# A change to a kernel

A Trainium2 kernel in raw Bass for eight cores. Each change is traced through the code before it is run; then its result is given, and at the end why.

## The inputs

From the reference program:

~~~python
kernel_name = 'mk_macaron_d1_jaxref_r4_b54d39'
_drawn_inputs = setup_inputs
def setup_inputs(seed: int=0):
    np.random.seed(seed)
    _w = jnp.asarray
    def _L0_attn_setup():
        import jax, jax.numpy as jnp
        import numpy as np
        D_MODEL = 256
        NUM_HEADS = 16
        D_K = D_MODEL // NUM_HEADS
        THETA = 10000.0
        NEG_INF = -1000000000.0
        def _rope(x, positions):
            half = D_K // 2
            inv_freq = 1.0 / THETA ** (jnp.arange(0, D_K, 2, dtype=jnp.float32) / D_K)
            angles = positions.astype(jnp.float32)[:, None] * inv_freq
            cos, sin = (jnp.cos(angles), jnp.sin(angles))
            xe = x[..., 0::2]
            xo = x[..., 1::2]
            re = xe * cos - xo * sin
            ro = xe * sin + xo * cos
            return jnp.stack([re, ro], axis=-1).reshape(x.shape).astype(x.dtype)
        key = jax.random.key(seed)
        ks = jax.random.split(key, 5)
        sigma = np.sqrt(2.0 / (D_MODEL + D_MODEL))
        x = jax.random.normal(ks[0], (2, 512, D_MODEL), dtype=jnp.float32)
        mk = lambda k: (sigma * jax.random.normal(k, (D_MODEL, D_MODEL))).astype(jnp.float32)
        return {'x': x, 'Wq': mk(ks[1]), 'bq': jnp.zeros((D_MODEL,), jnp.float32), 'Wk': mk(ks[2]), 'bk': jnp.zeros((D_MODEL,), jnp.float32), 'Wv': mk(ks[3]), 'bv': jnp.zeros((D_MODEL,), jnp.float32), 'Wo': mk(ks[4]), 'bo': jnp.zeros((D_MODEL,), jnp.float32), 'token_positions': jnp.arange(512, dtype=jnp.int64) if jax.config.jax_enable_x64 else jnp.arange(512, dtype=jnp.int32)}
    _L0_attn_in = _L0_attn_setup()
    def _L0_ffn_setup():
        import jax, jax.numpy as jnp
        import numpy as np
        TOP_K = 2
        key = jax.random.key(seed)
        k1, k2, k3 = jax.random.split(key, 3)
        B, S, H, E = (4, 512, 256, 8)
        hidden_states = jax.random.normal(k1, (B, S, H), dtype=jnp.float32)
        Wg = jax.random.normal(k2, (H, E), dtype=jnp.float32) * H ** (-0.5)
        We = jax.random.normal(k3, (E, H, H), dtype=jnp.float32) * H ** (-0.5)
        be = jnp.zeros((E, H), dtype=jnp.float32)
        return {'hidden_states': hidden_states, 'Wg': Wg, 'We': We, 'be': be}
    _L0_ffn_in = _L0_ffn_setup()
    _d = {'L0_attn_x': _L0_attn_in['x'], 'L0_attn_Wq': _L0_attn_in['Wq'], 'L0_attn_bq': _L0_attn_in['bq'], 'L0_attn_Wk': _L0_attn_in['Wk'], 'L0_attn_bk': _L0_attn_in['bk'], 'L0_attn_Wv': _L0_attn_in['Wv'], 'L0_attn_bv': _L0_attn_in['bv'], 'L0_attn_Wo': _L0_attn_in['Wo'], 'L0_attn_bo': _L0_attn_in['bo'], 'L0_attn_token_positions': _L0_attn_in['token_positions'], 'L0_ffn_Wg': _L0_ffn_in['Wg'], 'L0_ffn_We': _L0_ffn_in['We'], 'L0_ffn_be': _L0_ffn_in['be']}
    _x0 = _d['L0_attn_x']
    _d['L0_attn_x'] = jax.random.normal(jax.random.fold_in(jax.random.key(seed), 1), (16, 1024, 256), dtype=_x0.dtype)
    del _x0
    return _d
def setup_inputs(seed=0):
    import zlib
    import numpy as np
    out = dict(_drawn_inputs(seed))
    spreads = {'L0_attn_bq': (0.0, 0.314),
     'L0_attn_bk': (0.0, 0.393),
     'L0_attn_bv': (0.0, 0.1),
     'L0_attn_bo': (0.0, 0.1),
     'L0_ffn_be': (0.0, 0.1)}
    factors = {}
    for name, (base, spread) in spreads.items():
        noise = np.random.default_rng([zlib.crc32(name.encode()), seed]).standard_normal(out[name].shape)
        drawn = base * np.exp(spread * noise) if base else spread * noise
        out[name] = jnp.asarray(drawn.astype(out[name].dtype))
    for name, factor in factors.items():
        out[name] = (out[name] * factor).astype(out[name].dtype)
    return out
~~~

## The kernel

This version passes the check below. Parts that the changes do not touch are left out, as marked.

~~~python
from contextlib import ExitStack
import numpy as np
import concourse.bass as bass
from concourse import mybir
F32 = mybir.dt.float32
FR = mybir.dt.float32r
U32 = mybir.dt.uint32
ALU = mybir.AluOpType
ACT = mybir.ActivationFunctionType
P = 128
CORES = 8
BATCHES = 16
B, S, D = BATCHES // CORES, 1024, 256
H, DK, E = 16, 16, 8
KC = D // P
UNIT = 512
TILES = UNIT // P
# ... lines 18 to 35 left out
class Chain:
    def __init__(self, eng, sem):
        self.eng, self.sem, self.k = eng, sem, 0
    def done(self, ins):
        ins.then_inc(self.sem, 1)
        self.k += 1
    def wait(self):
        self.eng.wait_ge(self.sem, self.k)
# ... lines 44 to 51 left out
def rows(ap, unit):
    return ap[:, bass.ds(unit * TILES, TILES), :]
def exists(unit):
    return 0 <= unit < UNITS
# ... lines 56 to 107 left out
class Kernel:
    def __init__(self, nc, ctx, args):
# ... lines 110 to 114 left out
        self.x_v = tiled(self.x.rearrange("b s d -> (b s) d"))
# ... lines 116 to 122 left out
    def sem(self, name):
        return self.ctx.enter_context(self.nc.semaphore(name))
    def sems(self, tag, names):
        return State(**{n: self.sem(f"{n}_{tag}") for n in names.split()})
    def place(self):
# ... lines 128 to 136 left out
        m.We = [keep.take(f"We{k}", [P, KC, E * D], FR) for k in range(2)]
        m.Wg = [keep.take(f"Wg{k}", [P, KC, P], FR) for k in range(2)]
        m.be = keep.take("be", [P, TILES, D], FR)
        m.Wo = square(keep, "Wo")
        m.iota, m.nhalf = keep.take("iota", [P, E]), keep.take("nhalf", [P, TILES])
        m.iota_int = keep.take("iota_int", [P, E], mybir.dt.int32)
# ... lines 143 to 147 left out
        m.hot, m.G = keep.take("hot", [P, TILES, 2, E]), keep.take("G", [P, TILES, 2, E])
        m.gates = [keep.take(f"gates{h}", [P, TILES, E]) for h in range(2)]
        m.Gh, m.Gw = keep.take("Gh", [P, TILES, E], FR), keep.take("Gw", [P, TILES, 32])
# ... lines 151 to 163 left out
        m.rawE = at.take("rawE", [P, KC, E * D])
# ... lines 165 to 171 left out
        a.X = [token_tiles(at, f"Xa{h}") for h in range(2)]
# ... lines 173 to 184 left out
        c.X = [token_tiles(c0, f"Xc{h}") for h in range(2)]
# ... lines 186 to 203 left out
        m.rawg, m.rawb = start.take("rawg", [P, KC, E]), start.take("rawb", [E, D])
        m.be_parts = [start.take(f"be_part{k}", [E, D], FR) for k in range(2)]
# ... lines 206 to 214 left out
    def weights(self):
# ... lines 216 to 219 left out
        w.experts_loaded = [self.sem(f"experts_loaded{c}") for c in range(E // 2)]
# ... lines 221 to 229 left out
    def sp_load_experts(self, sp):
        for e in range(E):
            sp.dma_start(self.mem.rawE[:, :, e * D:(e + 1) * D],
                         self.We[e].rearrange("(k p) n -> p k n", p=P)).then_inc(self.w.experts_loaded[e // 2], 16)
    def pool_spread_bias(self, pool):
        m, w = self.mem, self.w
        pool.wait_ge(w.small_ready, 1)
        for i in range(TILES):
            for n, part in enumerate((0, 0, 1)):
                row = 32 * i + E * n
                pool.dma_start(m.be[row:row + E, i, :].bitcast(F32),
                               m.be_parts[part][:].bitcast(F32)).then_inc(w.bias_spread, 16)
    def pool_constants(self, pool):
        m, w = self.mem, self.w
        pool.memset(m.ident[:], 0.0).then_inc(w.made, 1)
        pool.wait_ge(w.made, 1)
        pool.affine_select(out=m.ident[:], in_=m.ident[:], compare_op=ALU.not_equal, fill=1.0,
                           base=0, pattern=[[-1, P]], channel_multiplier=1).then_inc(w.made, 1)
        pool.iota(m.iota_int[:], pattern=[[1, E]], base=0, channel_multiplier=0).then_inc(w.made, 1)
        pool.wait_ge(w.made, 3)
        pool.tensor_copy(m.iota[:], m.iota_int[:]).then_inc(w.made, 1)
        pool.memset(m.nhalf[:], -0.5).then_inc(w.made, 1)
        for zeros in (m.be, *m.Wg):
            pool.memset(zeros[:].bitcast(F32), 0.0).then_inc(w.made, 1)
        pool.wait_ge(w.made, 5)
    def pe_turn_square(self, pe, n):
        m, w = self.mem, self.w
        pe.wait_ge(w.squares_loaded, 16 * len(self.SQUARES))
        if n >= 2:
            pe.wait_ge(w.squares_ready, n - 1)
        for ki in range(KC):
            for ko in range(KC):
                ins = pe.transpose(self.a.psW[:, 2 + n % 2, ki * D + ko * P:ki * D + (ko + 1) * P],
                                   m.rawsq[:, n, ko, ki * P:(ki + 1) * P], m.ident[:])
        ins.then_inc(w.turned, 1)
    def square_parts(self, n):
        return (self.w.square[self.SQUARES[n]][k][:].rearrange("p k n -> p (k n)") for k in range(2))
    def act_square(self, act, n):
        w = self.w
        hi, lo = self.square_parts(n)
        act.wait_ge(w.turned, n + 1)
        act.activation(hi, self.a.psW[:, 2 + n % 2, :], ACT.Copy).then_inc(w.squares_hi, 1)
    def dve_square(self, dve, n):
        w = self.w
        hi, lo = self.square_parts(n)
        dve.wait_ge(w.squares_hi, n + 1)
        dve.tensor_tensor(lo, self.a.psW[:, 2 + n % 2, :], hi.bitcast(F32), ALU.subtract).then_inc(w.squares_ready, 1)
    def dve_small(self, dve):
        m, w = self.mem, self.w
        own = Chain(dve, w.own)
        def split(hi, lo, src):
            own.done(dve.tensor_copy(hi, src))
            own.wait()
            own.done(dve.tensor_tensor(lo, src, hi.bitcast(F32), ALU.subtract))
        dve.wait_ge(w.made, 8)
        dve.wait_ge(w.router_loaded, 16)
        split(m.Wg[0][:, :, 0:E], m.Wg[1][:, :, 0:E], m.rawg[:])
        dve.wait_ge(w.bias_loaded, 16)
# ... lines 288 to 302 stand in the diff
                              ALU.subtract).then_inc(w.experts_lo, 1)
    def layernorm_state(self, tag, n, xn):
        ln = self.sems(tag, "mv_ready rs_ready xn_ready")
        ln.st, ln.mv, (ln.ve, ln.nm, ln.rs, ln.nb) = self.mem.stats[n]
        ln.xn = xn
        return ln
    def dve_moments(self, dve, own, src, ln, i):
        own.done(dve.bn_stats(ln.st[:, i, :], src[:, i, :]))
    def dve_mv(self, dve, own, ln, n):
        own.wait()
        for i in range(TILES):
            own.done(dve.bn_aggr(ln.mv[:, i, :], ln.st[:, i, :]))
        own.wait()
        if n > 0:
            dve.wait_ge(ln.rs_ready, n)
        own.done(dve.tensor_scalar(ln.ve[:], ln.mv[:, :, 1], EPS, None, ALU.add))
        dve.tensor_scalar(ln.nm[:], ln.mv[:, :, 0], -1.0, None, ALU.mult).then_inc(ln.mv_ready, 1)
    def pool_rs(self, pool, ln, own, n):
        pool.wait_ge(ln.mv_ready, n + 1)
        if n > 0:
            pool.wait_ge(ln.xn_ready, 2 * n)
        own.done(pool.tensor_tensor(ln.rs[:], ln.ve[:], self.mem.nhalf[:], ALU.pow))
        own.wait()
        pool.tensor_tensor(ln.nb[:], ln.nm[:], ln.rs[:], ALU.mult).then_inc(ln.rs_ready, 1)
    def act_norm(self, act, ln, src, n):
        act.wait_ge(ln.rs_ready, n + 1)
        for i in range(TILES):
            ins = act.activation(ln.xn[:, i, :], src[:, i, :], ACT.Identity, scale=ln.rs[:, i:i + 1],
                                 bias=ln.nb[:, i:i + 1])
            if i % 2:
                ins.then_inc(ln.xn_ready, 1)
    def ffn_state(self, tag, mem, ps_experts, ps_work, names):
        s = self.sems(tag, names + " turned hi_ready lo_ready logitsT logitsT_out logits gap_ready e2_ready gates_ready "
                      "gates_turned gates_out bias_ready acc_set experts combined summed own pool_own")
        s.psE, s.psW = ps_experts, ps_work
        s.X, s.xT, s.odd, s.acc = mem.X, mem.xT, mem.odd, mem.acc
        s.ln = self.layernorm_state(tag, 0, mem.xn)
        return s
    def turn(self, pe, s, src, bank, pair, signal):
        for i in range(2):
            for k in range(KC):
                ins = pe.transpose(s.psW[:, bank, (k * 2 + i) * P:(k * 2 + i + 1) * P],
                                   src[:, 2 * pair + i, k * P:(k + 1) * P], self.mem.ident[:])
        ins.then_inc(signal, 1)
    def turned_view(self, s, bank):
        return s.psW[:, bank, :].rearrange("p (k n) -> p k n", k=KC)
    def three(self, pe, out, stationary, moving):
        n, total = 0, 3 * KC
        for k in range(KC):
            for a, b in ((0, 0), (0, 1), (1, 0)):
                ins = pe.matmul(out, stationary(a, k), moving(b, k), start=(n == 0), stop=(n == total - 1))
# ... lines 354 to 362 stand in the diff
                pe.wait_ge(s.combined, (tile - 1) * 4 + c + 1)
            self.three(pe, s.psE[:, c, :], lambda a, k: s.xT[u % 2][a][:, k, i * P:(i + 1) * P],
                       lambda a, k: m.We[a][:, k, c * 512:(c + 1) * 512]).then_inc(s.experts, 1)
    def pe_turn_unit(self, pe, s, v):
        for pair in range(2):
            pe.wait_ge(s.ln.xn_ready, 2 * v + pair + 1)
            if v > 0:
                pe.wait_ge(s.acc_set, 2 * v)
            self.turn(pe, s, s.ln.xn, pair, pair, s.turned)
    def act_hi(self, act, s, v):
        for pair in range(2):
            act.wait_ge(s.turned, 2 * v + pair + 1)
            act.activation(s.xT[v % 2][0][:, :, pair * 2 * P:(pair + 1) * 2 * P],
                           self.turned_view(s, pair), ACT.Copy).then_inc(s.hi_ready, 1)
    def dve_lo(self, dve, s, v):
        hi, lo = s.xT[v % 2]
        for pair in range(2):
            dve.wait_ge(s.hi_ready, 2 * v + pair + 1)
            a = slice(pair * 2 * P, (pair + 1) * 2 * P)
            dve.tensor_tensor(lo[:, :, a], self.turned_view(s, pair), hi[:, :, a].bitcast(F32),
                              ALU.subtract).then_inc(s.lo_ready, 1)
    def pe_router(self, pe, s, v):
        m = self.mem
        pe.wait_ge(s.hi_ready, 2 * v + 2)
        pe.wait_ge(s.lo_ready, 2 * v + 2)
        if v == 0:
            pe.wait_ge(self.w.small_ready, 1)
        self.three(pe, s.psW[:, 0, :], lambda a, k: m.Wg[a][:, k, :],
                   lambda a, k: s.xT[v % 2][a][:, k, :]).then_inc(s.logitsT, 1)
    def act_router(self, act, s, v):
        act.wait_ge(s.logitsT, v + 1)
        for i in range(TILES):
            ins = act.activation(self.mem.lT[32 * i:32 * i + 32, :], s.psW[0:32, 0, i * P:(i + 1) * P], ACT.Copy)
        ins.then_inc(s.logitsT_out, 1)
    def pe_logits(self, pe, s, v):
        pe.wait_ge(s.logitsT_out, v + 1)
        pe.transpose(s.psW[:, 1, 0:P], self.mem.lT[:], self.mem.ident[:]).then_inc(s.logits, 1)
    def dve_router(self, dve, s, own, v):
        m = self.mem
        dve.wait_ge(s.logits, v + 1)
        L = s.psW[:, 1, 0:P].rearrange("p (i n) -> p i n", i=TILES)
        for i in range(TILES):
            own.done(dve.max(m.m8[:, i, :], L[:, i, 0:E]))
        own.wait()
        for i in range(TILES):
            own.done(dve.max_index(m.i8[:, i, :], m.m8[:, i, :], L[:, i, 0:E]))
        dve.tensor_tensor(m.d[:], m.m8[:, :, 1], m.m8[:, :, 0], ALU.subtract).then_inc(s.gap_ready, 1)
        own.wait()
        own.done(dve.tensor_copy(m.top[:], m.i8[:, :, 0:2]))
        dve.wait_ge(s.e2_ready, v + 1)
        own.done(dve.tensor_scalar(m.den[:], m.e2[:], 2.0, 2.0, ALU.mult, ALU.add))
# ... lines 414 to 417 left out
        wide = [P, TILES, 2, E]
# ... lines 419 to 428 left out
        own.done(dve.tensor_copy(m.Gw[:, :, 0:E], m.Gh[:].bitcast(F32)))
        own.done(dve.tensor_copy(m.Gw[:, :, 2 * E:3 * E], m.Gh[:].bitcast(F32)))
        dve.tensor_tensor(m.Gw[:, :, E:2 * E], gates[:], m.Gh[:].bitcast(F32),
                          ALU.subtract).then_inc(s.gates_ready, 1)
    def act_gap(self, act, s, v):
        act.wait_ge(s.gap_ready, v + 1)
        act.activation(self.mem.e2[:], self.mem.d[:], ACT.Exp).then_inc(s.e2_ready, 1)
    def pe_gates(self, pe, s, v):
        pe.wait_ge(s.gates_ready, v + 1)
        pe.transpose(s.psW[:, 0, 0:P], self.mem.Gw[:].rearrange("p i c -> p (i c)"),
                     self.mem.ident[:]).then_inc(s.gates_turned, 1)
    def act_gates(self, act, s, v):
        act.wait_ge(s.gates_turned, v + 1)
        act.activation(self.mem.GT[:], s.psW[:, 0, 0:P], ACT.Copy).then_inc(s.gates_out, 1)
    def pe_bias(self, pe, s, v):
        m = self.mem
        pe.wait_ge(s.gates_out, v + 1)
        if v == 0:
            pe.wait_ge(self.w.bias_spread, 16 * 3 * TILES)
        for pair in range(2):
            pe.matmul(s.psW[:, 1 - pair, :], m.GT[:], m.be[:, 2 * pair:2 * pair + 2, :].rearrange(
                "p i n -> p (i n)"), start=True, stop=True).then_inc(s.bias_ready, 1)
    def dve_acc_set(self, dve, s, v):
        m = self.mem
        for pair in range(2):
            dve.wait_ge(s.bias_ready, 2 * v + pair + 1)
            t = slice(2 * pair, 2 * pair + 2)
            dve.tensor_tensor(s.acc[v % 2][:, t, :], s.psW[:, 1 - pair, :].rearrange("p (i n) -> p i n", i=2),
                              s.X[v % 2][:, t, :], ALU.add).then_inc(s.acc_set, 1)
    def dve_combine(self, dve, s, own, u, i, half):
        m = self.mem
        acc, odd, gates = s.acc[u % 2][:, i, :], s.odd[u % 2][:, i, :], m.gates[u % 2]
        tile = u * TILES + i
        if i == 0 and half == 0:
            dve.wait_ge(s.acc_set, 2 * u + 2)
        for c in (2 * half, 2 * half + 1):
            if c:
                own.wait()
            dve.wait_ge(s.experts, tile * 4 + c + 1)
            own.done(dve.scalar_tensor_tensor(out=acc, in0=s.psE[:, c, 0:D], scalar=gates[:, i, 2 * c:2 * c + 1],
                                              in1=acc, op0=ALU.mult, op1=ALU.add))
            gate = gates[:, i, 2 * c + 1:2 * c + 2]
            if c == 0:
                ins = dve.tensor_scalar(odd, s.psE[:, c, D:2 * D], gate, None, ALU.mult)
            else:
                dve.wait_ge(s.combined, tile * 4 + c)
                ins = dve.scalar_tensor_tensor(out=odd, in0=s.psE[:, c, D:2 * D], scalar=gate, in1=odd,
                                               op0=ALU.mult, op1=ALU.add)
            ins.then_inc(s.combined, 1)
    def pool_sum(self, pool, s, u, i):
        pool.wait_ge(s.combined, (u * TILES + i) * 4 + 4)
        acc = s.acc[u % 2][:, i, :]
        pool.tensor_tensor(acc, acc, s.odd[u % 2][:, i, :], ALU.add).then_inc(s.summed, 1)
    def phase_a(self):
        s = self.ffn_state("a", self.mem.a, self.mem.ps[0], self.mem.ps[1],
                           "consts turned2 hi2 lo2 qk_ready qk_out v_ready v_out rot_q rot_k qk_stored v_stored gw_zero")
        s.ln2 = self.layernorm_state("a2", 1, self.mem.xn2)
        s.x_loaded, s.x1_stored = ([self.sem(f"{n}{h}") for h in range(2)] for n in ("x_loaded", "x1_stored"))
        s.qk_hi, s.qk_lo = ([self.sem(f"{q}_{k}") for q in ("q", "k")] for k in ("hi", "lo"))
# ... lines 488 to 497 stand in the diff
        for t, bias in enumerate((self.bq, self.bk)):
            sp.dma_start(m.bqk[:, t, :], bias.rearrange("(p e) -> p e", e=2)).then_inc(s.consts, 16)
        sp.dma_start(m.bv[:], self.bv.partition_broadcast(P)).then_inc(s.consts, 16)
        sp.dma_start(m.bo[:], self.bo.partition_broadcast(P)).then_inc(s.consts, 16)
    CONSTS = 16 * 6
    def sp_store_qk(self, sp, p, t):
        m, s = self.mem, self.a
        at = bass.ds(p % 2 * UNIT, UNIT)
        dst = self.qs[p // 2, :, :, p % 2] if t == 0 else self.ks[p // 2, :, :, :, at]
        dst = dst.rearrange("t (e i) h n -> t e h i n", e=2)
        for e in range(2):
            for k in range(2):
                sp.wait_ge((s.qk_hi, s.qk_lo)[k][t], 2 * p + e + 1)
                sp.dma_start(dst[k, e], m.parts[t][e][k][:].bitcast(F32)).then_inc(s.qk_stored, 16)
    def sp_store_v(self, sp, p):
        sp.wait_ge(self.a.v_out, 2 * p + 2)
        sp.dma_start(rows(self.v_v, p), self.mem.V[:]).then_inc(self.a.v_stored, 16)
    def sp_wait_projected(self, sp, p):
        sp.wait_ge(self.a.qk_stored, 128 * p + 128)
        sp.wait_ge(self.a.v_stored, 16 * p + 16)
    def sp_step_a(self, sp, u):
        m, s = self.mem, self.a
        if exists(u - 1):
            for t in range(2):
                self.sp_store_qk(sp, u - 1, t)
            self.sp_store_v(sp, u - 1)
            self.sp_wait_projected(sp, u - 1)
        if u == 2:
            self.sp_load_qk(sp, 0)
            self.sp_load_v(sp, 0)
        if exists(u):
            sp.wait_ge(s.summed, TILES * u + TILES)
            sp.dma_start(rows(self.x1_v, u), s.acc[u % 2][:]).then_inc(s.x1_stored[u % 2], 16)
        v = u + 3
        if 2 <= v < UNITS:
            sp.wait_ge(s.acc_set, 2 * v - 2)
            sp.dma_start(s.X[v % 2][:], rows(self.x_v, v)).then_inc(s.x_loaded[v % 2], 16)
    def pe_tail(self, pe):
        m, s, w = self.mem, self.a, self.w
        def turn(p):
            for pair in range(2):
                pe.wait_ge(s.ln2.xn_ready, 2 * p + pair + 1)
                if p > 0:
                    pe.wait_ge(s.v_out, 2 * p - 1 + pair)
                self.turn(pe, s, s.ln2.xn, 2 + pair, pair, s.turned2)
        def project(p, t):
            if p == 0:
                pe.wait_ge(w.squares_ready, len(self.SQUARES))
            if t == 0:
                pe.wait_ge(s.hi2, 2 * p + 2)
                pe.wait_ge(s.lo2, 2 * p + 2)
            for e in range(2):
                if t == 1:
                    pe.wait_ge(s.qk_out, p * 4 + e + 1)
                W = w.square[("Wq", "Wk")[t]]
                self.three(pe, s.psW[:, 2 + e, :], lambda a, k: W[a][:, k, e:D:2],
                           lambda a, k: m.x2T[a][:, k, :]).then_inc(s.qk_ready, 1)
        def project_v(p):
            for pair in range(2):
                pe.wait_ge(s.qk_out, p * 4 + 3 + pair)
                for i in range(2):
                    t = 2 * pair + i
                    ins = self.three(pe, s.psW[:, 2 + pair, i * D:(i + 1) * D],
                                     lambda a, k: m.x2T[a][:, k, t * P:(t + 1) * P],
                                     lambda a, k: w.square["Wv"][a][:, k, :])
                ins.then_inc(s.v_ready, 1)
        return {"turn": turn, "project_q": lambda p: project(p, 0), "project_k": lambda p: project(p, 1),
                "project_v": project_v}
    def pe_step_a(self, pe, u):
        s, tail = self.a, self.pe_tail(pe)
        v, p = u + 1, u - 1
# ... lines 569 to 577 stand in the diff
        if u > 0:
            self.pe_experts(pe, s, u, 0, 0)
            self.pe_experts(pe, s, u, 0, 1)
        if u == 0:
            for n in range(2):
                self.pe_turn_square(pe, n)
        if exists(v):
            self.pe_turn_unit(pe, s, v)
        if exists(u):
            self.pe_experts(pe, s, u, 1, 0)
        if exists(v):
            self.pe_router(pe, s, v)
        if exists(u):
            self.pe_experts(pe, s, u, 1, 1)
        if exists(p):
            tail["turn"](p)
        if exists(v):
            self.pe_logits(pe, s, v)
        if exists(u):
            self.pe_experts(pe, s, u, 2, 0)
        if exists(p):
            tail["project_q"](p)
        if exists(v):
            self.pe_gates(pe, s, v)
        if exists(p):
            tail["project_k"](p)
        if exists(u):
            self.pe_experts(pe, s, u, 2, 1)
        if exists(v):
            self.pe_bias(pe, s, v)
        if u == 0:
            for n in range(2, 4):
                self.pe_turn_square(pe, n)
        if exists(p):
            tail["project_v"](p)
        if exists(u):
            self.pe_experts(pe, s, u, 3, 0)
            self.pe_experts(pe, s, u, 3, 1)
    def act_tail(self, act):
        m, s = self.mem, self.a
        def norm(p):
            if p > 0:
                act.wait_ge(s.turned2, 2 * p)
            self.act_norm(act, s.ln2, s.acc[p % 2], p)
        def hi(p):
            for pair in range(2):
                act.wait_ge(s.turned2, 2 * p + pair + 1)
                act.activation(m.x2T[0][:, :, pair * 2 * P:(pair + 1) * 2 * P],
                               self.turned_view(s, 2 + pair), ACT.Copy).then_inc(s.hi2, 1)
        def out(p, t):
            if p == 0 and t == 0:
                act.wait_ge(s.consts, self.CONSTS)
            if p > 0 and t == 0:
                act.wait_ge(s.rot_q, 2 * p)
                act.wait_ge(s.rot_k, 2 * p)
            for e in range(2):
                act.wait_ge(s.qk_ready, p * 4 + 2 * t + e + 1)
                act.activation(m.raw[t][e][:], s.psW[:, 2 + e, :], ACT.Identity,
                               bias=m.bqk[:, t, e:e + 1]).then_inc(s.qk_out, 1)
        def part_hi(p, t):
            if p > 0 and t == 0:
                act.wait_ge(s.qk_stored, 128 * p)
            for e in range(2):
                act.wait_ge((s.rot_q, s.rot_k)[t], 2 * p + e + 1)
                act.activation(m.parts[t][e][0][:], m.rot[t][e][:], ACT.Copy).then_inc(s.qk_hi[t], 1)
        def out_v(p):
            if p > 0:
                act.wait_ge(s.v_stored, 16 * p)
            for pair in range(2):
                act.wait_ge(s.v_ready, 2 * p + pair + 1)
                act.activation(m.V[:, 2 * pair:2 * pair + 2, :],
                               s.psW[:, 2 + pair, :].rearrange("p (i n) -> p i n", i=2),
                               ACT.Copy).then_inc(s.v_out, 1)
        return {"norm": norm, "hi": hi, "out_q": lambda p: out(p, 0), "out_k": lambda p: out(p, 1),
                "hi_q": lambda p: part_hi(p, 0), "hi_k": lambda p: part_hi(p, 1), "out_v": out_v}
    def act_step_a(self, act, u):
        m, s, tail = self.mem, self.a, self.act_tail(act)
        v, n, p = u + 1, u + 2, u - 1
# ... lines 656 to 662 stand in the diff
        if exists(p):
            tail["norm"](p)
        if exists(v):
# ... lines 666 to 677 stand in the diff
            self.act_gates(act, s, v)
        if u == 0:
            for square in range(2, 4):
                self.act_square(act, square)
        if exists(p):
            for stage in ("out_k", "hi_q", "out_v", "hi_k"):
                tail[stage](p)
    def rotate(self, eng, own, t, p, signal):
        m, s = self.mem, self.a
        at = slice(p % 2 * UNIT, (p % 2 + 1) * UNIT)
        if p == 0:
            eng.wait_ge(s.consts, self.CONSTS)
        eng.wait_ge(s.qk_out, p * 4 + 2 * t + 2)
        for e in range(2):
            own.done(eng.tensor_tensor(m.prod[t][0][:], m.raw[t][0][:], (m.cos, m.sin)[e][:, at], ALU.mult))
            own.done(eng.tensor_tensor(m.prod[t][1][:], m.raw[t][1][:], (m.sin, m.cos)[e][:, at], ALU.mult))
            own.wait()
            if p > 0 and e == 0:
                eng.wait_ge(s.qk_lo[t], 2 * p)
                eng.wait_ge(s.qk_hi[t], 2 * p)
            eng.tensor_tensor(m.rot[t][e][:], m.prod[t][0][:], m.prod[t][1][:],
                              (ALU.subtract, ALU.add)[e]).then_inc(signal, 1)
            eng.wait_ge(signal, 2 * p + e + 1)
    def split_lo(self, eng, t, p):
        m, s = self.mem, self.a
        if p > 0:
            eng.wait_ge(s.qk_stored, 128 * p)
        for e in range(2):
            eng.wait_ge(s.qk_hi[t], 2 * p + e + 1)
            eng.tensor_tensor(m.parts[t][e][1][:], m.rot[t][e][:], m.parts[t][e][0][:].bitcast(F32),
                              ALU.subtract).then_inc(s.qk_lo[t], 1)
    def pool_tail(self, pool, own):
        s = self.a
        return {"rs": lambda p: self.pool_rs(pool, s.ln2, own, p),
                "rotate_k": lambda p: self.rotate(pool, own, 1, p, s.rot_k),
                "lo_k": lambda p: self.split_lo(pool, 1, p)}
    def pool_step_a(self, pool, own, u):
        s, tail = self.a, self.pool_tail(pool, own)
        n, p = u + 2, u - 1
        if exists(p):
            tail["rs"](p)
        if exists(u):
            self.pool_sum(pool, s, u, 0)
        if exists(n):
            self.pool_rs(pool, s.ln, own, n)
        if exists(u):
            self.pool_sum(pool, s, u, 1)
        if exists(p):
            tail["rotate_k"](p)
            tail["lo_k"](p)
        if exists(u):
            self.pool_sum(pool, s, u, 2)
            self.pool_sum(pool, s, u, 3)
    def dve_tail(self, dve, own):
        m, s = self.mem, self.a
        def stats(p):
            for i in range(TILES):
                dve.wait_ge(s.summed, TILES * p + i + 1)
                self.dve_moments(dve, own, s.acc[p % 2], s.ln2, i)
            self.dve_mv(dve, own, s.ln2, p)
        def lo(p):
            for pair in range(2):
                dve.wait_ge(s.hi2, 2 * p + pair + 1)
                a = slice(pair * 2 * P, (pair + 1) * 2 * P)
                dve.tensor_tensor(m.x2T[1][:, :, a], self.turned_view(s, 2 + pair),
                                  m.x2T[0][:, :, a].bitcast(F32), ALU.subtract).then_inc(s.lo2, 1)
        return {"stats": stats, "lo": lo, "rotate_q": lambda p: self.rotate(dve, own, 0, p, s.rot_q),
                "lo_q": lambda p: self.split_lo(dve, 0, p)}
    def dve_step_a(self, dve, own, u):
        m, s, tail = self.mem, self.a, self.dve_tail(dve, own)
        v, n, p = u + 1, u + 2, u - 1
        if exists(u):
            self.dve_combine(dve, s, own, u, 0, 0)
        if exists(p):
# ... lines 752 to 770 stand in the diff
            tail["lo"](p)
        if exists(v):
            self.dve_router(dve, s, own, v)
        if u == 0:
            for square in range(2):
                self.dve_square(dve, square)
        if exists(u):
            self.dve_combine(dve, s, own, u, 2, 0)
        if exists(p):
            tail["rotate_q"](p)
        if exists(u):
            self.dve_combine(dve, s, own, u, 2, 1)
        if exists(v):
            if v >= 2:
                dve.wait_ge(s.x1_stored[v % 2], 16 * (v // 2))
                dve.wait_ge(s.ln2.xn_ready, 2 * v - 2)
            self.dve_acc_set(dve, s, v)
        if exists(p):
            tail["lo_q"](p)
        if u == 0:
            for square in range(2, 4):
                self.dve_square(dve, square)
        if exists(u):
            self.dve_combine(dve, s, own, u, 3, 0)
            self.dve_combine(dve, s, own, u, 3, 1)
    def fill(self, tail, maximum, turn):
        for place, item in enumerate(FILL):
            for stage, at in TAIL_AT.items():
                if at == place and stage in tail:
                    tail[stage](UNITS - 1)
            if item == "turn":
                turn(0, 0)
            else:
                maximum(0, item)
    def phase_b(self):
        m = self.mem
        s = self.sems("b", "v_loaded v_spread setup own_p scores_m maxed nb_ready m_turned m_out scores exps kept "
                      "rows_used sums_out own_d")
        s.qk_loaded, s.rows_set = ([self.sem(f"{n}{g}") for g in range(BUFFERS)] for n in ("qk_loaded", "rows_set"))
        s.o_stored, s.m_loaded = ([self.sem(f"{name}{n}") for n in range(2)] for name in ("o_stored", "m_loaded"))
        s.plan = score_plan()
        s.R, s.diag = len(s.plan), sum(r[3] for r in s.plan)
        s.orders = [step_order(s.plan, g) for g in range(ALL_GROUPS)]
        s.small = [("turn", 0)]
        for g, order in enumerate(s.orders):
            s.small += [("score", (g * s.R + r) * HG + h) if kind == "score" else ("turn", 2 * (g + r) + h)
                        for kind, r, h in order if kind in ("score", "turn")]
        s.place_of = {piece: n for n, piece in enumerate(s.small)}
        s.ring, s.ring_length = max_ring()
        assert GROUPS * s.ring_length % BANKS == 0
        s.psM = m.ps[0][:].rearrange("p b n -> p (b n)")
        s.psS, s.psO = [m.ps[1][:, n, :] for n in range(3)], m.ps[1][:, 3, :]
# ... lines 823 to 872 left out
        to = self.os[g // GROUPS, g % GROUPS]
# ... lines 874 to 1097 left out
    def phase_c(self):
        s = self.ffn_state("c", self.mem.c, self.mem.ps[1], self.mem.ps[0],
                           "o_turned attn_ready a_turned a_hi a_lo proj x2_ready x1_biased")
        s.x1_loaded, s.o_loaded, s.out_stored = ([self.sem(f"{n}{h}") for h in range(2)]
                                                 for n in ("x1_loaded", "o_loaded", "out_stored"))
        return s
    def sp_load_unit(self, sp, v):
# ... lines 1105 to 1121 left out
        sp.dma_start(s.X[v % 2][:], rows(self.x1_v, v)).then_inc(s.x1_loaded[v % 2], 16)
    def sp_step_c(self, sp, u):
# ... lines 1124 to 1126 left out
        if u == UNITS - 1:
            for i in range(TILES):
                sp.wait_ge(s.summed, TILES * u + i + 1)
                sp.dma_start(rows(self.out_v, u)[:, i, :],
                             s.acc[u % 2][:, i, :]).then_inc(s.out_stored[u % 2], 16)
        elif exists(u):
            sp.wait_ge(s.summed, TILES * u + TILES)
            sp.dma_start(rows(self.out_v, u), s.acc[u % 2][:]).then_inc(s.out_stored[u % 2], 16)
    def pe_front(self, pe):
# ... lines 1136 to 1164 left out
        def first(half):
            pe.wait_ge(self.b.exps, ALL_GROUPS * self.b.R * HG)
            pe.wait_ge(self.b.sums_out, 2 * ALL_GROUPS)
            self.pe_experts(pe, s, 0, 0, half)
# ... lines 1169 to 1174 left out
    def act_front(self, act):
# ... lines 1176 to 1181 left out
        def norm(n):
            if n > 0:
                act.wait_ge(s.turned, 2 * n)
            self.act_norm(act, s.ln, s.X[n % 2], n)
        return ({"a_hi": a_hi, "norm": norm},
                {"hi": lambda v: self.act_hi(act, s, v), "logits_out": lambda v: self.act_router(act, s, v),
                 "gap": lambda v: self.act_gap(act, s, v), "gates_out": lambda v: self.act_gates(act, s, v)})
    def pool_front(self, pool, own):
        m, s = self.mem, self.c
        def bias(n):
            pool.wait_ge(s.x1_loaded[n % 2], 16 * (n // 2) + 16)
            for i in range(TILES):
                ins = pool.tensor_tensor(s.X[n % 2][:, i, :], s.X[n % 2][:, i, :], m.bo[:], ALU.add)
            ins.then_inc(s.x1_biased, 1)
        return {"bias": bias, "rs": lambda n: self.pool_rs(pool, s.ln, own, n)}, {}
    def dve_front(self, dve, own):
# ... lines 1198 to 1214 left out
        def x2(n):
            dve.wait_ge(s.x1_biased, n + 1)
            for pair in range(2):
                dve.wait_ge(s.proj, 2 * n + pair + 1)
                t = slice(2 * pair, 2 * pair + 2)
                dve.tensor_tensor(s.X[n % 2][:, t, :], s.psW[:, 2 + pair, :].rearrange("p (i n) -> p i n", i=2),
                                  s.X[n % 2][:, t, :], ALU.add).then_inc(s.x2_ready, 1)
            dve.wait_ge(s.x2_ready, 2 * n + 2)
            for i in range(TILES):
                self.dve_moments(dve, own, s.X[n % 2], s.ln, i)
            self.dve_mv(dve, own, s.ln, n)
# ... lines 1226 to 1249 left out
    def program(self):
# ... lines 1251 to 1270 left out
                    self.sp_load_unit(sp, 1)
            self.sp_store_sums(sp, ALL_GROUPS - 1)
            for u in range(-1, UNITS):
                self.sp_step_c(sp, u)
            for h, stores in enumerate((UNITS // 2, UNITS // 2 - 1 + TILES)):
                sp.wait_ge(c.out_stored[h], 16 * stores)
        @block.tensor
        def _(pe):
            pe.wait_ge(w.made, 2)
            for u in range(-2, UNITS):
                self.pe_step_a(pe, u)
            self.fill(self.pe_tail(pe), lambda g, item: self.pe_max(pe, g, item),
                      lambda g, j: self.pe_turn_maxima(pe, g, j))
            n_stages, v_stages = self.pe_front(pe)
            for g in range(ALL_GROUPS):
                front = self.front((n_stages, v_stages), g)
                self.pe_step_b(pe, g, front)
            for r in range(b.R - LAG, b.R):
                self.pe_weigh(pe, ALL_GROUPS - 1, r)
            self.front_rest(front)
            for u in range(UNITS):
                v, n = exists(u + 1), exists(u + 2)
                if u > 0:
                    self.pe_experts(pe, c, u, 0, 0)
                if v:
                    v_stages["turn"](u + 1)
                if u > 0:
                    self.pe_experts(pe, c, u, 0, 1)
                if n:
                    n_stages["turn0"](u + 2)
                    n_stages["turn1"](u + 2)
                if v:
                    v_stages["router"](u + 1)
                self.pe_experts(pe, c, u, 1, 0)
                if n:
                    n_stages["turn2"](u + 2)
                    n_stages["turn3"](u + 2)
                if v:
                    v_stages["logits"](u + 1)
                self.pe_experts(pe, c, u, 1, 1)
                if n:
                    n_stages["turn_a"](u + 2)
                self.pe_experts(pe, c, u, 2, 0)
                if v:
                    v_stages["gates"](u + 1)
                self.pe_experts(pe, c, u, 2, 1)
                if n:
                    n_stages["proj"](u + 2)
                if v:
                    v_stages["bias"](u + 1)
                self.pe_experts(pe, c, u, 3, 0)
# ... lines 1322 to 1328 stand in the diff
            n_stages, v_stages = self.act_front(act)
            for g in range(ALL_GROUPS):
                front = self.front((n_stages, v_stages), g)
                self.act_step_b(act, g, front)
            self.act_take_sums(act, ALL_GROUPS - 1, 1)
            self.front_rest(front)
            for u in range(UNITS):
                v, n = exists(u + 1), exists(u + 2)
                if v:
                    for stage in ("hi", "logits_out", "gap"):
                        v_stages[stage](u + 1)
                if n:
                    n_stages["a_hi"](u + 2)
                if v:
                    v_stages["gates_out"](u + 1)
                if n:
                    n_stages["norm"](u + 2)
        @block.gpsimd
        def _(pool):
            own_a, own_b, own_c = (Chain(pool, x) for x in (a.pool_own, b.own_p, c.pool_own))
            self.pool_constants(pool)
            self.pool_early_b(pool, own_b)
            for u in range(-2, UNITS):
                if u == 1:
                    pool.wait_ge(w.experts_lo, E // 2)
                    pool.wait_ge(w.small_ready, 1)
                    pool.wait_ge(a.summed, TILES)
                    self.pool_rows(pool, own_b, 0)
                self.pool_step_a(pool, own_a, u)
                if u == -2:
                    self.pool_spread_bias(pool)
            tail = self.pool_tail(pool, own_a)
            tail["group_1"] = lambda p: self.pool_group_1(pool, own_b)
            self.fill(tail, lambda g, item: None, lambda g, j: None)
            self.pool_spread_v(pool, 0)
            n_stages, v_stages = self.pool_front(pool, own_c)
            for g in range(ALL_GROUPS):
                front = self.front((n_stages, v_stages), g)
                self.pool_step_b(pool, own_b, g, front)
            self.front_rest(front)
            for u in range(UNITS):
                n = exists(u + 2)
                if n:
                    n_stages["bias"](u + 2)
                self.pool_sum(pool, c, u, 0)
                self.pool_sum(pool, c, u, 1)
                if n:
                    n_stages["rs"](u + 2)
                self.pool_sum(pool, c, u, 2)
                self.pool_sum(pool, c, u, 3)
        @block.vector
# ... lines 1380 to 1445 left out
~~~

## The check

Each version is built for the chip and then run in the instruction-level simulator with its race detector on. The run must end, and the outputs must be finite and agree with the reference within bounds. A version can fail by a data race, a semaphore race, a deadlock, NaN or inf, wrong values, a read of memory that it has not written, or a refusal by the build. The simulator fills memory that was never written with NaN and refuses most reads of bytes that still belong to an earlier tile.

## Change 1, to the kernel above

~~~diff
--- before.py
+++ after.py
@@ -288,15 +288,15 @@
         split(m.be_parts[0][:], m.be_parts[1][:], m.rawb[:])
         own.wait()
         dve.drain().then_inc(w.small_ready, 1)
-    def act_experts_hi(self, act, half):
+    def act_experts_hi(self, act, *chunks):
         m, w = self.mem, self.w
-        for c in (2 * half, 2 * half + 1):
+        for c in chunks:
             act.wait_ge(w.experts_loaded[c], 32)
             a = slice(c * 512, (c + 1) * 512)
             act.activation(m.We[0][:, :, a], m.rawE[:, :, a], ACT.Copy).then_inc(w.experts_hi, 1)
-    def dve_experts_lo(self, dve, half):
+    def dve_experts_lo(self, dve):
         m, w = self.mem, self.w
-        for c in (2 * half, 2 * half + 1):
+        for c in range(E // 2):
             dve.wait_ge(w.experts_hi, c + 1)
             a = slice(c * 512, (c + 1) * 512)
             dve.tensor_tensor(m.We[1][:, :, a], m.rawE[:, :, a], m.We[0][:, :, a].bitcast(F32),
@@ -354,9 +354,11 @@
                 n += 1
         return ins
     def pe_experts(self, pe, s, u, i, half):
+        self.pe_expert_pairs(pe, s, u, i, 2 * half, 2 * half + 1)
+    def pe_expert_pairs(self, pe, s, u, i, *pairs):
         m = self.mem
         tile = u * TILES + i
-        for c in (2 * half, 2 * half + 1):
+        for c in pairs:
             if tile == 0 and s is self.a:
                 pe.wait_ge(self.w.experts_lo, c + 1)
             if tile > 0:
@@ -488,10 +490,11 @@
         return s
     def sp_start(self, sp):
         m, s = self.mem, self.a
-        sp.dma_start(s.X[0][:], rows(self.x_v, 0)).then_inc(s.x_loaded[0], 16)
+        for i in range(TILES):
+            sp.dma_start(s.X[0][:, i], self.x_v[:, i]).then_inc(s.x_loaded[0], 16)
         self.sp_load_small(sp)
+        sp.dma_start(s.X[1][:], rows(self.x_v, 1)).then_inc(s.x_loaded[1], 16)
         self.sp_load_experts(sp)
-        sp.dma_start(s.X[1][:], rows(self.x_v, 1)).then_inc(s.x_loaded[1], 16)
         self.sp_load_squares(sp)
         sp.dma_start(m.cos[:], self.cos).then_inc(s.consts, 16)
         sp.dma_start(m.sin[:], self.sin).then_inc(s.consts, 16)
@@ -569,9 +572,9 @@
         if u == -1:
             self.pe_turn_unit(pe, s, v)
             self.pe_router(pe, s, v)
-            self.pe_experts(pe, s, v, 0, 0)
+            self.pe_expert_pairs(pe, s, v, 0, 0)
             self.pe_logits(pe, s, v)
-            self.pe_experts(pe, s, v, 0, 1)
+            self.pe_expert_pairs(pe, s, v, 0, 1, 2, 3)
             self.pe_gates(pe, s, v)
             self.pe_bias(pe, s, v)
             return
@@ -656,7 +659,7 @@
         if exists(v):
             self.act_hi(act, s, v)
             if v == 0:
-                self.act_experts_hi(act, 1)
+                self.act_experts_hi(act, 0, 1, 2)
         if u == 0:
             for square in range(2):
                 self.act_square(act, square)
@@ -666,12 +669,16 @@
             self.act_router(act, s, v)
         if exists(p):
             tail["hi"](p)
-        if exists(v):
+        if u == -1:
+            self.act_experts_hi(act, 3)
+        if exists(v) and u >= 0:
             self.act_gap(act, s, v)
         if exists(n):
             if n > 0:
                 act.wait_ge(s.turned, 2 * n)
             self.act_norm(act, s.ln, s.X[n % 2], n)
+        if u == -1:
+            self.act_gap(act, s, v)
         if exists(p):
             tail["out_q"](p)
         if exists(v):
@@ -752,19 +759,21 @@
             tail["stats"](p)
         if exists(u):
             self.dve_combine(dve, s, own, u, 0, 1)
-        if v == 0:
-            self.dve_experts_lo(dve, 0)
+        def moments():
+            for i in range(TILES):
+                dve.wait_ge(s.x_loaded[n % 2], 16 * i + 16 if n == 0 else 16 * (n // 2) + (16, 64)[n % 2 == 0])
+                self.dve_moments(dve, own, s.X[n % 2], s.ln, i)
+            self.dve_mv(dve, own, s.ln, n)
+        if n == 1:
+            moments()
         if exists(v):
             self.dve_lo(dve, s, v)
         if v == 0:
-            self.dve_experts_lo(dve, 1)
+            self.dve_experts_lo(dve)
         if exists(u):
             self.dve_combine(dve, s, own, u, 1, 0)
-        if exists(n):
-            dve.wait_ge(s.x_loaded[n % 2], 16 * (n // 2) + 16)
-            for i in range(TILES):
-                self.dve_moments(dve, own, s.X[n % 2], s.ln, i)
-            self.dve_mv(dve, own, s.ln, n)
+        if exists(n) and n != 1:
+            moments()
         if exists(u):
             self.dve_combine(dve, s, own, u, 1, 1)
         if exists(p):
@@ -1322,7 +1331,6 @@
                 self.pe_experts(pe, c, u, 3, 1)
         @block.scalar
         def _(act):
-            self.act_experts_hi(act, 0)
             for u in range(-2, UNITS):
                 self.act_step_a(act, u)
             self.fill(self.act_tail(act), lambda g, item: None, lambda g, j: self.act_turn(act, g, j))
~~~

### Trace

1. The diff, in order.
- `act_experts_hi(*chunks)` and `dve_experts_lo` over all four chunks: We, rawE, semaphores experts_hi, experts_lo.
- `pe_expert_pairs`: same body, the pairs given by the caller; psE banks.
- `sp_start`: unit 0 of x as four DMAs, one per token tile, into `s.X[0]`, all on `x_loaded[0]`; X[1] load moved ahead of the experts.
- `pe_step_a` at u=-1: pair 0, logits, pairs 1,2,3.
- `act_step_a`: chunks 0,1,2 after `act_hi`, chunk 3 after the router copy, gap after the norm at u=-1.
- `dve_step_a`: `moments()` with a wait per tile; for n=1 before `dve_lo`; all experts_lo after `dve_lo`.
- `program`: `act_experts_hi(act, 0)` removed.

2. Expert split values. ACT at u=-1 issues chunks 0,1,2 and then 3, each after `experts_loaded[c]` at 32, which is the full total of its two DMAs. experts_hi therefore counts 1,2,3,4 in chunk order. DVE waits for `c + 1` and splits 0..3, and PE at tile 0 waits for `experts_lo, c + 1`. The count names the right chunk each time. The removed call at the head of the ACT block covered chunks 0 and 1, and both now appear in the 0,1,2 call, so no chunk lacks a writer. Each chunk keeps its own 512 columns.

3. Could the new orders at u=-1 form a cycle?
- DVE: moments(1) needs x_loaded[1] at 16, which SP issues with no wait printed before it. `dve_mv` with n=1 waits for `rs_ready >= 1`. That comes from `pool_rs` n=0 in Pool step u=-2, ahead of `pool_spread_bias`, and needs only mv_ready 1.
- DVE then runs `dve_lo`, which needs hi_ready 1 and 2. ACT gives those after turned 1 and 2, which PE gives after xn_ready 1 and 2 from the u=-2 norm.
- DVE experts_lo for chunks 0..2 needs experts_hi 3, issued by ACT right after `act_hi`. Chunk 3 waits until ACT passes `act_router`, which needs logitsT 1. PE gives that after lo_ready 2, already issued on DVE before experts_lo, and small_ready.
- PE pair 0 needs experts_lo 1; logits needs logitsT_out 1; pair 3 needs experts_lo 4. All are upstream.
- ACT norm(1) needs turned 2 and rs_ready 2. Pool gives rs_ready 2 after mv_ready 2 and xn_ready 2, both already met or issued. The gap copy then waits for gap_ready 1 from `dve_router`, which follows experts_lo 4. DVE waits there for e2_ready 1, which ACT gives next.
The placement of `dve_small` is in left-out lines; small_ready depends on made, router and bias loads, none of them on these stages. No cycle appears.

4. Are the shared statistics safe with moments(1) earlier? `ln.st` is read by `bn_aggr` of n=0, whose completion `own.wait()` in `dve_mv` covers. `ln.ve` and `ln.nm` of n=0 are read by Pool; DVE overwrites them only after `dve.wait_ge(ln.rs_ready, n)` with n=1. `ln.rs` and `ln.nb` are rewritten by Pool after xn_ready 2. `xn` is rewritten by ACT only after turned 2. These hold.

5. PSUM banks. At u=-1 pair 0 writes psE bank 0, logits write psW bank 1, and pairs 1..3 write psE banks 1..3. psW bank 1 was last read by `act_hi` and `dve_lo`; `pe_router` already waited for hi_ready 2 and lo_ready 2. Bank 0 is read by `act_router`, and `pe_gates` writes it after gates_ready, which follows logits and hence logitsT_out. No engine pair meets in a bank.

6. Semaphore totals on x_loaded. `x_loaded[0]` gets 4·16 = 64 for unit 0, then 16 for each even unit. For n=2 the wait is 16·1 + 64 = 80; for n=0 it is 16, 32, 48, 64. For n=1 it is 16·0 + 16 = 16, and n=3 gives 32. Later totals agree: the n=2 load is issued after acc_set 2, which is downstream of all four tile waits of n=0, so it cannot reach the earlier waits.

7. Do the intermediate waits of n=0 name the tile they protect? SP issues
`for i in range(TILES): sp.dma_start(s.X[0][:, i], self.x_v[:, i]).then_inc(s.x_loaded[0], 16)`
with no wait between them, so four DMAs are in flight on one semaphore. DVE does `dve.wait_ge(s.x_loaded[...], 16 * i + 16 ...)` and then `bn_stats` on `src[:, i, :]`.
The DMA page of the Trainium skill says that each DMA's 16 is the sum of +1 writes from up to 16 engines that finish independently. It says that when two DMAs in flight share a semaphore, an intermediate multiple of 16 can be filled by a later DMA's early engines. Each tile spans 128 partitions, so k is 16 here. For i=0, value 16 can be 15 increments of tile 0 plus one of tile 1 from a fast engine. DVE would then read partitions of tile 0 not yet landed. The same holds at 32 and 48. Only 64 is sound.

8. Could anything close step 7? Being on one SP queue does not: the page states that completion is not FIFO per issuing engine. `act_norm` reads X[0] only after rs_ready, downstream of the wait for 64, so ACT is safe. DVE's reads of tiles 0..2 have nothing but the intermediate waits. The old code had one DMA and one wait of 16 on this semaphore. Elsewhere the printed multi-DMA semaphores are waited at group totals: experts_loaded at 32, consts at `16 * 6`, qk_stored at `128 * p + 128`. The suspicion stands as an actual fault: waits at 16, 32 and 48 that increments of different DMAs can meet.

9. Operand shapes. `s.X[0][:, i]` and `self.x_v[:, i]` are both [128, 256] slices when x_v has rows on partitions, tiles next, as `rows` indexes it. `dve_moments` keeps its operands. The X[1] load has moved, but its destination and semaphore are unchanged, and its only load before n=1 gives 16. These are legal.

10. Weighing. Expert chunk counts, the reordered ACT and DVE stages, statistics and banks all close. One fault remains: DVE waits at 16, 32 and 48 on `x_loaded[0]` while four unordered DMAs raise it. The order of the waits against increments is ambiguous by construction, so a race detector should report the semaphore before any value suffers; reading the landing tile as a data race is the second possibility. The values in a simulated run may well be right if the DMAs happen to complete in order. Forecast: a semaphore race on x_loaded[0] at the first unit.

Verdict before the run: it fails with a semaphore race (chance of passing: 10 in 100).

### Result

The version failed with a semaphore race.

~~~text
SemaphoreRace: DVE (I-5878) waits for semaphore $153 x_loaded0 >= 16, which can be met by SP (I-183) (incremented it to 16) and also by SP (I-186) (incremented it to 64): on hardware the wait may pass after either.
~~~

## Trying a fix

Step 7 found it: I-183 and I-186 are the loads of tiles 0 and 3, and $153 is their shared x_loaded0, whose wait for 16 names neither. Each tile needs its own semaphore. Perhaps `dve_mv` also needs its `rs_ready` wait before rewriting `ln.mv`, now that moments(1) comes earlier.

~~~diff
--- before.py
+++ after.py
@@ -311,9 +311,9 @@
     def dve_mv(self, dve, own, ln, n):
         own.wait()
+        if n > 0:
+            dve.wait_ge(ln.rs_ready, n)
         for i in range(TILES):
             own.done(dve.bn_aggr(ln.mv[:, i, :], ln.st[:, i, :]))
         own.wait()
-        if n > 0:
-            dve.wait_ge(ln.rs_ready, n)
         own.done(dve.tensor_scalar(ln.ve[:], ln.mv[:, :, 1], EPS, None, ALU.add))
         dve.tensor_scalar(ln.nm[:], ln.mv[:, :, 0], -1.0, None, ALU.mult).then_inc(ln.mv_ready, 1)
@@ -487,4 +487,5 @@
         s.ln2 = self.layernorm_state("a2", 1, self.mem.xn2)
         s.x_loaded, s.x1_stored = ([self.sem(f"{n}{h}") for h in range(2)] for n in ("x_loaded", "x1_stored"))
+        s.x_tile = [self.sem(f"x_tile{i}") for i in range(TILES - 1)] + [s.x_loaded[0]]
         s.qk_hi, s.qk_lo = ([self.sem(f"{q}_{k}") for q in ("q", "k")] for k in ("hi", "lo"))
         return s
@@ -492,5 +493,5 @@
         m, s = self.mem, self.a
         for i in range(TILES):
-            sp.dma_start(s.X[0][:, i], self.x_v[:, i]).then_inc(s.x_loaded[0], 16)
+            sp.dma_start(s.X[0][:, i], self.x_v[:, i]).then_inc(s.x_tile[i], 16)
         self.sp_load_small(sp)
         sp.dma_start(s.X[1][:], rows(self.x_v, 1)).then_inc(s.x_loaded[1], 16)
@@ -762,5 +763,5 @@
         def moments():
             for i in range(TILES):
-                dve.wait_ge(s.x_loaded[n % 2], 16 * i + 16 if n == 0 else 16 * (n // 2) + (16, 64)[n % 2 == 0])
+                dve.wait_ge(s.x_tile[i] if n == 0 else s.x_loaded[n % 2], 16 * (n // 2) + 16)
                 self.dve_moments(dve, own, s.X[n % 2], s.ln, i)
             self.dve_mv(dve, own, s.ln, n)
~~~

Tiles 0 to 2 get three new semaphores, and tile 3 alone brings x_loaded[0] to 16, so unit 2 is awaited at 32. The earlier `rs_ready` wait also orders the read of `ln.mv` by `ln.nm`, and it adds no cycle, as Pool needs only the previous `mv_ready`. The main risks are the semaphore total and a fault that the first message hid among the reordered expert stages. Chance of passing: 83 in 100.

The patched version passed the check.

The run bears out that a semaphore of its own for each tile load of unit 0 removes the race; a single wait for 64 on the shared semaphore would also name all four loads, but would give up the waits per tile. The patched version was not run on a chip. The split loads and the reordered stages stay. "`dve_mv` also needs" is unproven: no message named `ln.mv`, and `own.wait()` at the head of `dve_mv` waits for the n=1 `bn_stats`, which DVE issues after the n=0 reads of `ln.mv`, and so already covers them. The moved wait holds `bn_aggr` behind Pool. "Pool needs only the previous `mv_ready`" is false: `pool_rs` for n > 0 also waits for `xn_ready`.

## Why change 1 failed

The Trainium skill's page on DMA bandwidth and descriptors gives the rule: each engine adds 1 separately, and a later DMA's early increments can fill an earlier count. By that rule a chip could be harmed too: `bn_stats` could read partitions of a tile that had not landed.

The first kernel loaded unit 0 with one DMA, waited for in full, and held the n=2 load behind `sp.wait_ge(s.acc_set, 2 * v - 2)`.

The trace in hindsight. Step 7 decided it, and step 8 ruled out queue order.

Step 8 is false in "The old code had one DMA and one wait of 16 on this semaphore". It had one DMA per even unit, with waits of 16 for n=0 and 32 for n=2, the second load held by `acc_set`. Step 3 is false in "The gap copy": `act_gap` runs `ACT.Exp`.

Step 6 recounts correctly: 16, 32, 48, 64, then 80 for n=2. Step 4 leaves out that `ln.nm` is computed from `ln.mv`, which `bn_aggr` rewrites for n=1.

The patched version keeps the ACT, PE and DVE reordering, which bears out step 3's finding of no cycle, in the simulator. Step 3 rested partly on the left-out placement of `dve_small` and the left-out body of `sp_load_small`. Step 9's layout of `x_v` was inferred from `rows`.

To carry over. When one DMA is split into several with per-piece waits, check whether pieces in flight share a semaphore. If they do, of that semaphore's counts only the group's full total proves that a given piece has landed. An early wait is then sound with its piece on a semaphore of its own, or with the later pieces held back until that piece has landed.
